# Three-layer graph attention with edge features, normalisation and log-softmax

A Trainium2 kernel in Tile, and a series of changes to it. Each change is traced through the code, then its result is given.

`main_path` walks edges in chunks of 512 for each of three layers, grouped into units of up to `LB` = 4 chunks that share one PSUM bank, each chunk owning 32 partitions. TensorE transposes edge features, adds a node mask to the scores and forms weighted sums; ScalarE does the exponentials and copies, VectorE the maxima and normalisation, and the SP queue loads features and query slices and stores partial sums to DRAM. Side work (`begin`, `keys`, `late`, `judge`, `finish`, `pick`) is written as generators, mostly stepped once per chunk by `advance()` or `go_on()`, so their yields fix its place in code order. Tracked accesses supply the semaphores and the tile pools supply the slots, while `manual_schedule` is given all five engines. `judge()` sets `irregular`, which selects `general_path` when the graph does not suit the fast path.

## The inputs

The reference program's inputs, by name, type and shape:

~~~text
x: float32 [6250, 64]
src: int32 [206250]
dst: int32 [206250]
edge_attr_64: float32 [206250, 64]
L0_gnn_Wq: float32 [3, 64, 64]
L0_gnn_bq: float32 [3, 64]
L0_gnn_Wk: float32 [3, 64, 64]
L0_gnn_bk: float32 [3, 64]
L0_gnn_Wv: float32 [3, 64, 64]
L0_gnn_bv: float32 [3, 64]
L0_gnn_We: float32 [3, 64, 64]
L0_gnn_Ws: float32 [3, 64, 64]
L0_gnn_bs: float32 [3, 64]
L0_gnn_ln_gamma: float32 [2, 64]
L0_gnn_ln_beta: float32 [2, 64]
~~~

## The kernel

This version passes the check below. Parts that the changes do not touch are left out, as marked.

~~~python
from contextlib import ExitStack
import concourse.bass as bass
import concourse.tile as tile
from concourse import mybir
from concourse.bass import ds
from concourse.masks import make_identity
from concourse._compat import with_exitstack
F32 = mybir.dt.float32
I32 = mybir.dt.int32
BF16 = mybir.dt.bfloat16
AF = mybir.ActivationFunctionType
ALU = mybir.AluOpType
AX = mybir.AxisListType
ENG = mybir.EngineType
P = 128
D = 64
L = 3
T = 4
CH = T * P
BIG = 1.0e30
M_INIT = -1.0e20
NONE = 1.0e6
EPS = 1e-5
W = 32
BITS = 5
FAR = 2.0**100
GS = 4
LB = 4
FB = 5
KB = 8
PAUSES = (0, 3, 4)
LEAD = 3
@with_exitstack
def general_path(
    ctx: ExitStack,
    tc: tile.TileContext,
    x: bass.AP,
    src: bass.AP,
    dst: bass.AP,
    ea: bass.AP,
# ... lines 41 to 52 left out
):
    nc = tc.nc
    N = out.shape[0]
    NB = x.shape[0] // P
    NC = dst.shape[0]
    GS = 4
    groups = [(g, min(GS, NB - g)) for g in range(0, NB, GS)]
    J = -(-NC * NB // P)
    const = ctx.enter_context(tc.tile_pool(name="const", bufs=1))
    dram = ctx.enter_context(tc.tile_pool(name="dram", bufs=1, space=bass.MemoryType.DRAM))
    state = ctx.enter_context(tc.tile_pool(name="state", bufs=1))
    psum = ctx.enter_context(tc.tile_pool(name="psum", bufs=2, space=bass.MemoryType.PSUM))
    def ps(tag):
        return psum.tile([P, 512], F32, tag=tag, name=f"ps_{tag}")
    ident = const.tile([P, P], F32, name="ident")
    make_identity(nc, ident)
    wcat = const.tile([D, L, 3 * D], F32, name="wcat")
    bcat = const.tile([P, L, 3 * D], F32, name="bcat")
# ... lines 71 to 74 left out
    wq = const.tile([D, L, D], F32, name="wq")
    nc.sync.dma_start(wq, Wq.rearrange("l i o -> i l o"))
    bqT = const.tile([D, L], F32, name="bqT")
    with nc.allow_non_contiguous_dma(reason="three columns"):
        nc.scalar.dma_start(bqT, bq.rearrange("l o -> o l"))
    we = const.tile([D, L, D], F32, name="we")
    nc.sync.dma_start(we, We.rearrange("l i o -> i l o"))
    ev = const.tile([P, L, D], F32, name="ev")
    nc.sync.dma_start(ev[D:P], We.rearrange("l i o -> i l o"))
    eq = const.tile([D, L, P], F32, name="eq")
    pw = ps("a")
    for i in range(L):
        nc.vector.tensor_copy(ev[:D, i, :], ident[:D, :D])
        nc.vector.tensor_copy(eq[:, i, :D], ident[:D, :D])
        nc.tensor.transpose(pw[:D, i * D : (i + 1) * D], we[:, i, :], ident[:D, :D])
        nc.vector.tensor_copy(eq[:, i, D:], pw[:D, i * D : (i + 1) * D])
    gb = const.tile([P, L - 1, 2, D], F32, name="gb")
    nc.scalar.dma_start(gb[:, :, 0, :], gamma.partition_broadcast(P))
    nc.scalar.dma_start(gb[:, :, 1, :], beta.partition_broadcast(P))
    eps = const.tile([P, 1], F32, name="eps")
    nc.vector.memset(eps, EPS)
    src_sb = const.tile([P, NC * T], I32, name="src_sb")
    nc.scalar.dma_start(src_sb, src)
    y = state.tile([P, NB, D], F32, name="y")
    nc.sync.dma_start(y, x.rearrange("(b p) d -> p b d", p=P))
    sk = state.tile([P, NB, D], F32, name="sk")
    qq = state.tile([P, NB * P], F32, name="qq")
    acc = state.tile([P, NB * P], F32, name="acc")
    meta = state.tile([P, NB, 3], F32, name="meta")
    pairs = dram.tile([P * J, 2], I32, name="pairs")
    n_pairs = const.tile([1, 1], I32, name="n_pairs")
    with tc.tile_pool(name="plan", bufs=1) as plan:
        NK = -(-NC // P)
        rows = plan.tile([P, NK, CH], I32, name="rows")
        first = plan.tile([P, NK], F32, name="first")
        last = plan.tile([P, NK], F32, name="last")
# ... lines 111 to 118 left out
        base = plan.tile([P, NB], F32, name="base")
        nc.gpsimd.iota(base, pattern=[[P, NB]], base=0, channel_multiplier=0, allow_small_or_imprecise_dtypes=True)
        chunk = plan.tile([P, NK], F32, name="chunk")
        nc.gpsimd.iota(chunk, pattern=[[P, NK]], base=0, channel_multiplier=1, allow_small_or_imprecise_dtypes=True)
        c_lo = plan.tile([P, NK], F32, name="c_lo")
        nc.vector.tensor_scalar(c_lo, chunk, -NONE, None, ALU.add)
        c_hi = plan.tile([P, NK], F32, name="c_hi")
        nc.vector.tensor_scalar(c_hi, chunk, 1.0, None, ALU.add)
        p_lo, p_hi = ps("a"), ps("s")
        for k in range(NK):
            has = plan.tile([P, NB], F32, tag="has", bufs=2, name="has")
            nc.vector.tensor_scalar(has, base, first[:, k : k + 1], None, ALU.is_gt)
            nc.vector.scalar_tensor_tensor(has, base, last[:, k : k + 1], has, ALU.is_le, ALU.mult)
            for col, p in ((c_lo, p_lo), (c_hi, p_hi)):
                m = plan.tile([P, NB], F32, tag="m", bufs=4, name="m")
                nc.vector.tensor_scalar(m, has, col[:, k : k + 1], None, ALU.mult)
                nc.tensor.transpose(p[:NB, k * P : (k + 1) * P], m, ident)
        span = plan.tile([NB, 3], F32, name="span")
# ... lines 137 to 141 left out
        ones = plan.tile([NB, P], F32, name="ones")
        nc.vector.memset(ones, 1.0)
        spread = plan.tile([NB, 2, P], F32, name="spread")
        nc.vector.tensor_scalar(spread[:, 0, :], ones, span[:, 0:1], None, ALU.mult)
        nc.vector.tensor_scalar(spread[:, 1, :], ones, span[:, 2:3], None, ALU.mult)
        upto = plan.tile([NB, NB], F32, name="upto")
# ... lines 148 to 154 left out
        end = plan.tile([P, NB], F32, name="end")
        nc.vector.tensor_copy(end, p_end[:, :NB])
        shift = plan.tile([P, NB], F32, name="shift")
        nc.vector.tensor_copy(shift, p_first[:, :NB])
        step = plan.tile([P, NB], F32, name="step")
# ... lines 160 to 162 left out
        pair = plan.tile([P, J], F32, name="pair")
        nc.gpsimd.iota(pair, pattern=[[1, J]], base=0, channel_multiplier=J, allow_small_or_imprecise_dtypes=True)
        of_b = plan.tile([P, J], F32, name="of_b")
        nc.vector.memset(of_b, 0.0)
        of_c = plan.tile([P, J], F32, name="of_c")
        nc.vector.tensor_scalar(of_c, pair, shift[:, 0:1], None, ALU.add)
        for b in range(NB - 1):
            past = plan.tile([P, J], F32, tag="past", bufs=2, name="past")
# ... lines 171 to 173 left out
        both = plan.tile([P, J, 2], I32, name="both")
# ... lines 175 to 187 left out
    def norm(pool, t, i):
        stat = pool.tile([P, NB], F32, tag="stat", name="stat", bufs=2)
        sq = pool.tile([P, NB, D], F32, tag="sq", name="sq", bufs=1)
# ... lines 191 to 194 left out
        var = pool.tile([P, NB], F32, tag="stat", name="var", bufs=2)
# ... lines 196 to 202 left out
    for layer in range(L):
        table = dram.tile([NB * P, 2 * D], F32, name=f"table{layer}")
        with tc.tile_pool(name=f"node{layer}", bufs=2) as work:
            for g, n in groups:
# ... lines 207 to 209 left out
                xT = work.tile([D, GS * P], F32, name="xT")
# ... lines 211 to 213 left out
                qT = work.tile([D, GS * P], F32, name="qT")
# ... lines 215 to 218 left out
                kv = work.tile([P, GS, 2 * D], F32, name="kv")
# ... lines 220 to 237 left out
        with tc.tile_pool(name=f"ahead{layer}", bufs=1) as ahead, tc.tile_pool(name=f"edge{layer}", bufs=2) as work:
# ... lines 239 to 260 left out
            def attend(pipe, iv, loaded):
# ... lines 262 to 269 left out
                cur = work.tile([P, 3], F32, name="cur", bufs=3)
                nc.vector.tensor_copy(cur, meta[:, ds(b, 1), :])
                q = work.tile([P, P], F32, name="q", bufs=3)
# ... lines 273 to 276 left out
                featT = work.tile([P, CH], F32, name="featT")
# ... lines 278 to 280 left out
                score = work.tile([P, CH], F32, name="score")
                nc.vector.tensor_scalar(score, to, cur[:, 0:1], -BIG, ALU.not_equal, ALU.mult)
                new = work.tile([P, 2], F32, name="new", bufs=3)
# ... lines 284 to 293 left out
                neg = work.tile([P, 1], F32, name="neg", bufs=3)
                nc.vector.tensor_scalar(neg, new[:, 0:1], -1.0, None, ALU.mult)
                keep = work.tile([P, 1], F32, name="keep", bufs=3)
                nc.scalar.activation(keep, cur[:, 1:2], AF.Exp, bias=neg)
                total_p = work.tile([P, 1], F32, name="total_p", bufs=3)
                prob = work.tile([P, CH], F32, name="prob")
# ... lines 300 to 303 left out
                probT = work.tile([P, CH], F32, name="probT")
# ... lines 305 to 317 left out
        with tc.tile_pool(name=f"post{layer}", bufs=2) as work:
            inv = work.tile([P, NB], F32, name="inv", bufs=1)
            nc.vector.tensor_scalar(inv, meta[:, :, 2], 1.0e-30, None, ALU.max)
            nc.vector.reciprocal(inv, inv)
            for g, n in groups:
                w = work.tile([P, GS, P], F32, name="w")
# ... lines 324 to 332 left out
                wT = work.tile([P, GS * P], F32, name="wT")
# ... lines 334 to 348 left out
    with tc.tile_pool(name="end", bufs=1) as work:
        x0 = work.tile([P, NB, D], F32, name="x0")
        nc.sync.dma_start(x0, x.rearrange("(b p) d -> p b d", p=P))
        top = work.tile([P, NB], F32, name="top")
        nc.vector.tensor_reduce(top, y, AX.X, ALU.max)
        nc.vector.tensor_tensor(y, y, top.unsqueeze(2).to_broadcast([P, NB, D]), ALU.subtract)
        ex = work.tile([P, NB, D], F32, name="ex")
        nc.scalar.activation(ex, y, AF.Exp)
        lse = work.tile([P, NB], F32, name="lse")
# ... lines 358 to 387 left out
):
    nc = tc.nc
    N = out.shape[0]
    NB = x.shape[0] // P
    NC = dst.shape[0]
    NK = -(-NC // P)
    R = P + 2
# ... lines 395 to 408 left out
    const = ctx.enter_context(tc.tile_pool(name="const", bufs=1))
    dram = ctx.enter_context(tc.tile_pool(name="dram", bufs=1, space=bass.MemoryType.DRAM))
    state = ctx.enter_context(tc.tile_pool(name="state", bufs=1))
    psum = ctx.enter_context(tc.tile_pool(name="psum", bufs=2, space=bass.MemoryType.PSUM))
    inputs = ctx.enter_context(tc.tile_pool(name="inputs", bufs=2))
    picks = ctx.enter_context(tc.tile_pool(name="picks", bufs=2))
    feats = ctx.enter_context(tc.tile_pool(name="feats", bufs=FB))
    tos = ctx.enter_context(tc.tile_pool(name="tos", bufs=3))
    turns = ctx.enter_context(tc.tile_pool(name="turns", bufs=1))
    ahead = ctx.enter_context(tc.tile_pool(name="ahead", bufs=3))
    work = ctx.enter_context(tc.tile_pool(name="work", bufs=2))
    small = ctx.enter_context(tc.tile_pool(name="small", bufs=3))
    nodes = ctx.enter_context(tc.tile_pool(name="nodes", bufs=2))
    def ps(tag):
        return psum.tile([P, 512], F32, tag=tag, name=f"ps_{tag}", bufs=1 if tag in "gx" else 2)
    xins = [inputs.tile([P, NB, D], F32, name="xin")]
    start = inputs.tile([P, NB, D], F32, name="xin").rearrange("p b d -> p (b d)")
    def picked(layer, k):
        return batches[k][1] == LB and (layer or k >= LEAD)
    xts = [x] + [dram.tile([NB * P, D], F32, name=f"x{i}") for i in range(1, L)]
    HEAD = FB * LB * T
    src_a = const.tile([P, HEAD], I32, name="src_a")
    nc.sync.dma_start(src_a, src[:, :HEAD])
    src_b = const.tile([P, NC * T], I32, name="src_b")
    loaded = {}
    def fetch(layer, k):
        c0, m = batches[k]
        feat = feats.tile([P, LB, T, 2 * D], F32, name="feat")
        nc.sync.dma_start(
            feat[:, :m, :, D:].rearrange("p c t d -> p (c t) d"),
            ea[c0 : c0 + m].rearrange("c (t p) d -> p (c t) d", p=P),
        )
        loaded[layer, k] = feat
# ... lines 442 to 456 left out
    ident = const.tile([P, P], F32, name="ident")
    make_identity(nc, ident)
    count = const.tile([P, 1], F32, name="count")
    nc.gpsimd.iota(count, pattern=[[0, 1]], base=0, channel_multiplier=1, allow_small_or_imprecise_dtypes=True)
    assert NK * CH + 2 * NC <= NB * D
    rows = [start[:, k * CH : (k + 1) * CH].bitcast(I32) for k in range(NK)]
    for k in range(NK):
        n = min(P, NC - k * P)
        nc.sync.dma_start(rows[k][:n, :], dst[k * P : k * P + n, :])
    ke = const.tile([D, 2, L, D], F32, name="ke")
    nc.scalar.dma_start(ke[:, 0], Wk.rearrange("l i o -> i l o"))
    nc.scalar.dma_start(ke[:, 1], We.rearrange("l i o -> i l o"))
    wq = const.tile([D, L, D], F32, name="wq")
    nc.scalar.dma_start(wq, Wq.rearrange("l i o -> i l o"))
    bqT = const.tile([D, L], F32, name="bqT")
    bkT = const.tile([D, L], F32, name="bkT")
# ... lines 473 to 475 left out
    ws = const.tile([D, L, D], F32, name="ws")
    nc.scalar.dma_start(ws, Ws.rearrange("l i o -> i l o"))
    sb = const.tile([P, L, D], F32, name="sb")
    nc.scalar.dma_start(sb, bs.partition_broadcast(P))
    def rows_of(g, n):
        y = nodes.tile([P, GS, D], F32, name="xr")[:, :n]
        nc.sync.dma_start(y, x[g * P : (g + n) * P, :].rearrange("(j p) d -> p j d", p=P))
        return y
    def enter(b0, b1):
        nc.sync.dma_start(xins[0][:, b0:b1], x[b0 * P : b1 * P, :].rearrange("(j p) d -> p j d", p=P))
    enter(0, GS)
    enter(GS, 2 * GS)
# ... lines 488 to 492 left out
    spans = dram.tile([NK * P, 2], F32, name="spans")
    places = dram.tile([NC, BITS + 1, CH], BF16, name="places")
    base = const.tile([1, NC], I32, name="base")
    ends = turns.tile([1, NC, 2], F32, name="ends")
    span = const.tile([P, NK, 2], F32, name="span")
    tables = [dram.tile([(NB + 1) * P, R], F32, name=f"part{h}") for h in range(2)]
    empty = const.tile([P, R], F32, name="empty")
    qq = state.tile([P, (NB + 1) * P], F32, name="qq")
    sk = state.tile([P, NB, D + 1], F32, name="sk")
    eps = const.tile([P, 1], F32, name="eps")
    def locate(k):
        n = min(P, NC - k * P)
        place = turns.tile([P, CH], F32, name="place")
        nc.vector.tensor_scalar(place[:n], rows[k][:n], float(N), span[:n, k, 0:1], ALU.min, ALU.subtract)
        bits = turns.tile([P, BITS + 1, CH], BF16, name="bits")
        nc.vector.memset(bits[:, BITS, :], 1.0)
        for b in reversed(range(BITS)):
            nc.vector.tensor_scalar(bits[:n, b, :], place[:n], 2.0**b, None, ALU.is_ge)
            if b:
                nc.vector.scalar_tensor_tensor(place[:n], bits[:n, b, :], -(2.0**b), place[:n], ALU.mult, ALU.add)
            yield
        nc.sync.dma_start(places[k * P : k * P + n], bits[:n])
    own = const.tile([P, 1], F32, name="own")
    nc.vector.tensor_copy(own, count)
    bit = const.tile([P, BITS + 1], F32, name="bit")
    for b in (6, 5) + tuple(reversed(range(BITS))):
        h = bit[:, min(b, BITS) : min(b, BITS) + 1]
        nc.vector.tensor_scalar(h, own, 2.0**b, None, ALU.is_ge)
# ... lines 521 to 524 left out
    code = const.tile([P, LB * (BITS + 1)], F32, name="code")
    nc.vector.memset(code, 0.0)
    for j in range(LB):
        nc.vector.tensor_copy(
            code[j * W : (j + 1) * W, j * (BITS + 1) : (j + 1) * (BITS + 1)], bit[j * W : (j + 1) * W, :]
        )
    pc = ps("a")
    nc.tensor.transpose(pc[: LB * (BITS + 1), :P], code, ident)
    codeT = const.tile([LB * (BITS + 1), P], BF16, name="codeT")
    nc.vector.tensor_scalar(codeT, pc[: LB * (BITS + 1), :P], FAR, None, ALU.mult)
    nc.vector.memset(eps, EPS)
    nc.vector.memset(empty, 0.0)
# ... lines 537 to 548 left out
    eq = const.tile([D, L, P], F32, name="eq")
    def widen(i):
        pw = ps("a")
        for h in range(2):
            nc.tensor.transpose(pw[:D, h * D : (h + 1) * D], ke[:, h, i, :], ident[:D, :D])
        nc.vector.tensor_copy(eq[:, i, :], pw[:D, :P])
    def judge():
        for _ in range(8):
            yield
        first, last = ends[:, :, 0], ends[:, :, 1]
        need = start[0:1, NK * CH : NK * CH + NC]
        nc.vector.memset(need, 0.0)
        for (g, n), c in zip(groups, done):
            if c < NC:
                nc.vector.memset(need[:, c:], float((g + n) * P))
                yield
        have = start[0:1, NK * CH + NC : NK * CH + 2 * NC]
        nc.vector.memset(have, float((GS - 1) * P))
        for k in range(2, len(groups) + 1):
            nodes_ready = (groups[k][0] - 1) * P if k < len(groups) else NB * P
            nc.vector.memset(have[:, 6 + k - 2 :], float(nodes_ready))
            yield
        odd = turns.tile([1, 4, NC], BF16, name="odd")
        nc.vector.memset(odd, 0.0)
        nc.vector.tensor_tensor(odd[:, 0, :], last, first, ALU.subtract)
        nc.vector.tensor_scalar(odd[:, 0, :], odd[:, 0, :], float(W), None, ALU.is_ge)
        yield
        if NC > 2:
            nc.vector.tensor_tensor(odd[:, 1, : NC - 2], last[:, : NC - 2], first[:, 2:], ALU.is_ge)
        nc.vector.tensor_tensor(odd[:, 2, :], need, first, ALU.is_gt)
        yield
        nc.vector.tensor_tensor(odd[:, 3, :], first, have, ALU.is_gt)
        worst = turns.tile([1, 1], F32, name="worst")
        nc.vector.tensor_reduce(worst, odd.rearrange("o k c -> o (k c)"), AX.X, ALU.max)
        nc.vector.tensor_copy(irregular, worst)
    ve = const.tile([P, L, D], F32, name="ve")
    bvb = const.tile([P, L, D], F32, name="bvb")
    gb = const.tile([P, L - 1, 2, D], F32, name="gb")
    NT = NC // LB
    NH = -(-NB // KB)
    steps = [P * 2**b for b in range((NB - 1).bit_length())]
    LOW = KB.bit_length() - 1
    assert NT <= P
    key = const.tile([P, NT], F32, name="key")
    keyT = const.tile([NT, P], F32, name="keyT")
    which = const.tile([P, NT, KB], F32, name="which")
    rank = const.tile([P, NH], F32, name="rank")
    nc.gpsimd.iota(rank, pattern=[[P, NH]], base=0, channel_multiplier=1, allow_small_or_imprecise_dtypes=True)
    def keys():
        nc.scalar.dma_start(src_b, src)
        yield
        nc.vector.tensor_copy(key, src_b[:, LB * T - 1 : NT * LB * T : LB * T])
        low = turns.tile([P, NT], F32, name="low")
        h = turns.tile([P, 3, NT], F32, name="bits_of")
        nc.vector.memset(low, 0.0)
        for b in reversed(range(len(steps))):
            nc.vector.tensor_scalar(h[:, 0], key, float(steps[b]), None, ALU.is_ge)
            nc.vector.scalar_tensor_tensor(key, h[:, 0], -float(steps[b]), key, ALU.mult, ALU.add)
            if b < LOW:
                nc.vector.scalar_tensor_tensor(low, h[:, 0], 2.0**b, low, ALU.mult, ALU.add)
            elif b == len(steps) - 1:
                nc.vector.tensor_scalar(h[:, 1], h[:, 0], float(steps[b - LOW]), None, ALU.mult)
            else:
                nc.vector.scalar_tensor_tensor(h[:, 1], h[:, 0], float(steps[b - LOW]), h[:, 1], ALU.mult, ALU.add)
            yield
        if len(steps) > LOW:
            nc.vector.tensor_tensor(key, key, h[:, 1], ALU.add)
        for b in range(KB):
            nc.vector.tensor_scalar(which[:, :, b], low, float(b), None, ALU.is_equal)
        yield
        pt = ps("p")
        nc.tensor.transpose(pt[:NT, :P], key, ident)
        nc.vector.tensor_copy(keyT, pt[:NT, :P])
    def pick(layer, k):
        pk = ps("p")
        nc.tensor.matmul(pk[:, :P], ident[:NT, k : k + 1].to_broadcast([NT, P]), keyT, start=True, stop=True)
        hot = picks.tile([P, NH, P], F32, name="hot", bufs=1)
        for h in range(NH):
            nc.vector.tensor_scalar(hot[:, h, :], pk[:, :P], rank[:, h : h + 1], None, ALU.is_equal)
        yield
        px = ps("x").rearrange("p (b d) -> p b d", b=KB)
        for h in range(NH):
            b0, b1 = h * KB, min((h + 1) * KB, NB)
            nc.tensor.matmul(
                px[:, : b1 - b0, :].rearrange("p b d -> p (b d)"),
                hot[:, h, :],
                xins[layer][:, b0:b1, :].rearrange("p b d -> p (b d)"),
                start=(h == 0),
                stop=(h == NH - 1),
            )
            if h in PAUSES:
                yield
        rows = picks.tile([P, KB, D], F32, name="rows_of_b", bufs=1)
        nc.vector.tensor_tensor(rows, px, which[:, k, :].unsqueeze(2).to_broadcast([P, KB, D]), ALU.mult)
        nc.vector.tensor_reduce(
            loaded[layer, k][:, LB - 1, T - 1, :D], rows.rearrange("p b d -> p d b"), AX.X, ALU.add
        )
    def late():
        for g, n in groups + [(NB, 1)]:
# ... lines 648 to 650 left out
                    empty.unsqueeze(1).to_broadcast([P, n, R]),
                )
            if g == 0:
                nc.scalar.dma_start(ve[:D], Wv.rearrange("l i o -> i l o"))
                nc.scalar.dma_start(ve[D:P], We.rearrange("l i o -> i l o"))
                nc.scalar.dma_start(bvb, bv.partition_broadcast(P))
                nc.scalar.dma_start(gb[:, :, 0, :], gamma.partition_broadcast(P))
                nc.scalar.dma_start(gb[:, :, 1, :], beta.partition_broadcast(P))
            elif g // GS < L:
                widen(g // GS)
            yield
        for k in range(1, NK):
            yield from locate(k)
    def project(layer, g, n, y):
        pt = ps("a")
        for j in range(n):
            nc.tensor.transpose(pt[:D, j * P : (j + 1) * P], y[:, j, :], ident)
        xT = nodes.tile([D, GS * P], F32, name="xT")
        nc.vector.tensor_copy(xT[:, : n * P], pt[:D, : n * P])
        yield
        pq = ps("s")
        nc.tensor.matmul(pq[:D, : n * P], wq[:, layer, :], xT[:, : n * P], start=True, stop=True)
        qT = nodes.tile([D, GS * P], F32, name="qT")
        nc.scalar.activation(qT[:, : n * P], pq[:D, : n * P], AF.Identity, bias=bqT[:, layer : layer + 1])
        yield
        pe = ps("p")
        nc.tensor.matmul(pe[:, : n * P], eq[:, layer, :], qT[:, : n * P], start=True, stop=True)
        nc.scalar.activation(qq[:, g * P : (g + n) * P], pe[:, : n * P], AF.Copy, scale=D**-0.5)
        pk = ps("g")[:, : n * (D + 1)].rearrange("p (j c) -> p j c", j=n)
        for j in range(n):
            nc.tensor.matmul(pk[:, j, :D], xT[:, j * P : (j + 1) * P], ws[:, layer, :], start=True, stop=True)
            nc.tensor.matmul(
                pk[:, j, D:], qT[:, j * P : (j + 1) * P], bkT[:, layer : layer + 1], start=True, stop=True
            )
        nc.vector.tensor_tensor(
            sk[:, g : g + n, :D], pk[:, :, :D], sb[:, layer : layer + 1, :].to_broadcast([P, n, D]), ALU.add
        )
        nc.vector.tensor_scalar(sk[:, g : g + n, D], pk[:, :, D], D**-0.5, None, ALU.mult)
    def begin(g, n):
        yield from project(0, g, n, xins[0][:, g : g + n])
    def norm(t, n, i):
        stat = small.tile([P, GS, nc.vector.BN_STATS_DIM], F32, name="stat")
        mv = small.tile([P, GS, nc.vector.BN_AGGR_DIM], F32, name="mv")
# ... lines 694 to 697 left out
        dev = small.tile([P, GS], F32, name="dev")[:, :n]
        nc.scalar.activation(dev, mv[:, :n, 1], AF.Sqrt, bias=eps)
        yield
        nc.vector.reciprocal(dev, dev)
        for j in range(n):
            nc.vector.tensor_scalar(
                t[:, j, :], t[:, j, :], mv[:, j, 0:1], dev[:, j : j + 1], ALU.subtract, ALU.mult
            )
        if i is not None:
            for k, op in ((0, ALU.mult), (1, ALU.add)):
                nc.vector.tensor_tensor(t, t, gb[:, i, k : k + 1, :].to_broadcast([P, n, D]), op)
    def finish(layer, g, n):
        at_end = g + n == NB
        both = nodes.tile([P, 2, GS, R], F32, name="both")
# ... lines 712 to 715 left out
        xr = rows_of(g, n) if layer == L - 1 else None
        yield
        mm = small.tile([P, 2, GS], F32, name="mm")[:, :, :n]
        qb = sk[:, g : g + n, D].unsqueeze(1).to_broadcast([P, 2, n])
        nc.vector.tensor_tensor(mm, qb, both[:, :, :n, P], ALU.subtract)
        top = small.tile([P, GS], F32, name="top")[:, :n]
        nc.vector.tensor_tensor(top, mm[:, 0], mm[:, 1], ALU.max)
        nc.vector.tensor_tensor(mm, mm, top.unsqueeze(1).to_broadcast([P, 2, n]), ALU.subtract)
        nc.scalar.activation(mm, mm, AF.Exp)
        if at_end and layer < L - 1:
            nc.scalar.preload_act_table(AF.Sqrt)
        yield
        w = nodes.tile([P, 2, GS, P], F32, name="w", bufs=1)
        nc.vector.tensor_tensor(
            w[:, :, :n, :], both[:, :, :n, :P], mm.unsqueeze(3).to_broadcast([P, 2, n, P]), ALU.mult
        )
        nc.vector.tensor_tensor(w[:, 0, :n], w[:, 0, :n], w[:, 1, :n], ALU.add)
        yield
        pt = ps("a")
        for j in range(n):
            nc.tensor.transpose(pt[:, j * P : (j + 1) * P], w[:, 0, j, :], ident)
        wT = nodes.tile([P, GS * P], F32, name="wT")
        nc.scalar.copy(wT[:, : n * P], pt[:, : n * P])
        el = small.tile([P, 2, GS], F32, name="el")[:, :, :n]
        nc.vector.tensor_tensor(el, mm, both[:, :, :n, P + 1], ALU.mult)
        inv = small.tile([P, GS], F32, name="inv")
        has = small.tile([P, GS], F32, name="has")[:, :n]
# ... lines 743 to 746 left out
        vb = nodes.tile([P, GS, D], F32, name="vb")[:, :n]
# ... lines 748 to 753 left out
        nc.vector.tensor_tensor(vb, vb, sk[:, g : g + n, :D], ALU.add)
        yield
        po = ps("g")[:, : n * D].rearrange("p (j d) -> p j d", d=D)
        for j in range(n):
            nc.tensor.matmul(po[:, j, :], wT[:, j * P : (j + 1) * P], ve[:, layer, :], start=True, stop=True)
        if layer < L - 1:
            if g == 0:
                xins.append(inputs.tile([P, NB, D], F32, name="xin"))
            y = xins[layer + 1][:, g : g + n]
        else:
            y = nodes.tile([P, GS, D], F32, name="y")[:, :n]
# ... lines 765 to 769 left out
        if layer < L - 1:
            yield from norm(y, n, layer)
            nc.sync.dma_start(
                xts[layer + 1][g * P : (g + n) * P, :].rearrange("(j p) d -> p j d", p=P), y
            )
            written.add((layer, g))
            yield
            yield from project(layer + 1, g, n, y)
            return
        top = small.tile([P, GS], F32, name="high")[:, :n]
        nc.vector.tensor_reduce(top, y, AX.X, ALU.max)
        nc.vector.tensor_tensor(y, y, top.unsqueeze(2).to_broadcast([P, n, D]), ALU.subtract)
        ex = nodes.tile([P, GS, D], F32, name="ex")[:, :n]
# ... lines 783 to 785 left out
        nc.vector.tensor_tensor(y, y, xr, ALU.add)
        yield
        lse = small.tile([P, GS], F32, name="lse")
        nc.vector.tensor_reduce(lse[:, :n], ex, AX.X, ALU.add)
        nc.scalar.activation(lse[:, :n], lse[:, :n], AF.Ln)
        if at_end:
            nc.scalar.preload_act_table(AF.Sqrt)
        yield
        for j in range(n):
            nc.vector.tensor_scalar(y[:, j, :], y[:, j, :], lse[:, j : j + 1], None, ALU.subtract)
        yield from norm(y, n, None)
        full = min(n, N // P - g)
        if full:
# ... lines 799 to 803 left out
    def advance():
        for g in list(active):
            if next(g, active) is active:
                active.remove(g)
    class Unit:
        def __init__(self, layer, c, m):
            self.layer, self.c, self.m = layer, c, m
            self.b = []
            self.featT = []
            self.q = ahead.tile([P, LB, W], F32, name="q")
            self.to = tos.tile([LB * (BITS + 1), CH], BF16, name="to")
            nc.sync.dma_start(
                self.to[: m * (BITS + 1), :], places[c : c + m].rearrange("c b e -> (c b) e")
            )
        def ask(self, j):
            c = self.c + j
            b = nc.values_load(
                base[0:1, c : c + 1],
                engines=(ENG.SP,),
                min_val=0,
                max_val=NB * P,
                skip_runtime_bounds_check_because="the least of a chunk's nodes, NB*128 at most",
            )
            self.b.append(b)
            nc.sync.dma_start(self.q[:, j, :], qq[:, ds(b, W)])
        def feat(self, j):
            c = self.c + j
            return loaded[self.layer, c // LB][:, c % LB]
        def turn(self, j):
            featT = work.tile([P, CH], F32, name="featT", bufs=LB + 2)
            self.featT.append(featT)
            pt = ps("a")
            for t in range(T):
                nc.tensor.transpose(pt[:, t * P : (t + 1) * P], self.feat(j)[:, t, :], ident)
            nc.scalar.copy(featT, pt)
        def mask(self):
            self.p_s = ps("s")
            k, n = self.m * (BITS + 1), self.m * W
            nc.tensor.matmul(self.p_s[:n], codeT[:k, :n], self.to[:k, :], start=True, stop=False)
        def scores(self):
            n = self.m * W
            for j in range(self.m):
                nc.tensor.matmul(
                    self.p_s[j * W : (j + 1) * W, :], self.q[:, j, :], self.featT[j], start=False, stop=True
                )
            self.part = work.tile([P, R], F32, name="part", bufs=4)
            top = small.tile([P, 1], F32, name="most")
            nc.vector.tensor_reduce(top[:n], self.p_s[:n], AX.X, ALU.max)
            neg = self.part[:n, P : P + 1]
            nc.vector.tensor_scalar(neg, top[:n], -1.0, -M_INIT, ALU.mult, ALU.min)
            self.prob = work.tile([P, CH], F32, name="prob")
            nc.scalar.activation(
                self.prob[:n], self.p_s[:n], AF.Exp, bias=neg, accum_out=self.part[:n, P + 1 : P + 2]
            )
        def weights(self):
            n = self.m * W
            p_t = ps("p").rearrange("p (t n) -> p t n", t=T)
            for t in range(T):
                nc.tensor.transpose(p_t[:, t, :n], self.prob[:n, t * P : (t + 1) * P], ident[:n, :n])
            self.probT = work.tile([P, T, P], F32, name="probT")
            nc.vector.tensor_copy(self.probT[:, :, :n], p_t[:, :, :n])
        def sums(self):
            p_g = ps("g")
            for t in range(T):
                for j in range(self.m):
                    nc.tensor.matmul(
                        p_g[j * W : (j + 1) * W, :P],
                        self.probT[:, t, j * W : (j + 1) * W],
                        self.feat(j)[:, t, :],
                        start=(t == 0),
                        stop=(t == T - 1),
                    )
            n = self.m * W
            nc.scalar.copy(self.part[:n, :P], p_g[:n, :P])
        def store(self):
            for j, b in enumerate(self.b):
                nc.sync.dma_start(
                    tables[(self.c + j) % 2][ds(b, W), :], self.part[j * W : (j + 1) * W, :]
                )
    widen(0)
    first = begin(*groups[0])
    next(first)
    rest = locate(0)
    next(rest), next(rest)
    next(first)
    next(rest), next(rest)
    for _ in first:
        pass
    for _ in rest:
        pass
    nc.vector.tensor_copy(base, ends[:, :, 0])
    active.append(begin(*groups[1]))
    active.append(keys())
    active.append(late())
    active.append(judge())
    advance()
    waiting = [begin(g, n) for g, n in groups[2:]]
    NQ = 3
    chunks = {}
    def ask(layer, c):
        u, j = unit_of[c]
        if j == 0:
            chunks[layer, u] = Unit(layer, *units[u])
        chunks[layer, u].ask(j)
    def begin_layer(layer):
        for c in range(NQ):
            ask(layer, c)
    begin_layer(0)
    picking = []
    def go_on():
        for g in list(picking):
            if next(g, picking) is picking:
                picking.remove(g)
    for layer in range(L):
        todo = list(zip(done, groups))
        if picked(layer, 0):
            for _ in pick(layer, 0):
                pass
        for i in range(NC):
            u, j = unit_of[i]
            if i % LB == 1 and i // LB + 1 < len(batches) and picked(layer, i // LB + 1):
                picking.append(pick(layer, i // LB + 1))
            if i % LB == 0 and i // LB >= 2:
                k = i // LB - 2 + FB
                if k < len(batches):
                    fetch(layer, k)
                    gather(layer, k)
                elif layer + 1 < L and k - len(batches) < FB:
                    fetch(layer + 1, k - len(batches))
            if i + NQ < NC:
                ask(layer, i + NQ)
            if i == NC - 1 and layer + 1 < L:
                begin_layer(layer + 1)
            ended = [None] + [
                chunks[layer, unit_of[i - k][0]] if i >= k and unit_of[i - k][0] != unit_of[i - k + 1][0] else None
                for k in (1, 2, 3)
            ]
# ... lines 941 to 945 left out
                ended[1].mask()
                ended[1].scores()
            this = chunks[layer, u]
            assert not (picking and i == NC - 1)
            if i == NC - 1:
                if ended[2]:
                    ended[2].sums()
                if ended[1]:
                    ended[1].weights()
                this.mask()
            go_on()
            this.turn(j)
            if ended[3]:
                ended[3].store()
            while todo and todo[0][0] < NC and i >= sum(units[unit_of[todo[0][0] - 1][0]]) + 2:
                active.append(finish(layer, *todo.pop(0)[1]))
            if waiting:
                active.append(waiting.pop(0))
            advance()
            if i >= NC - 9:
# ... lines 966 to 977 left out
        while todo:
            active.append(finish(layer, *todo.pop(0)[1]))
        if layer + 1 < L:
            while not all((layer, g) in written for g, n in groups):
                advance()
            for k in range(FB):
                if (layer + 1, k) not in loaded:
                    fetch(layer + 1, k)
                gather(layer + 1, k)
# ... lines 987 to 989 left out
def kernel_body(tc: tile.TileContext, *args):
    nc = tc.nc
    with tc.tile_pool(name="flag", bufs=1) as pool:
        irregular = pool.tile([1, 1], I32, name="irregular")
        with tc.manual_schedule(engines={ENG.PE, ENG.DVE, ENG.Activation, ENG.SP, ENG.Pool}):
            main_path(tc, *args, irregular)
        flag = nc.values_load(irregular[0:1, 0:1], min_val=0, max_val=1, skip_runtime_bounds_check_because="a comparison")
        with tc.If(flag > 0):
            general_path(tc, *args)
_W = ["Wq", "bq", "Wk", "bk", "Wv", "bv", "We", "Ws", "bs", "ln_gamma", "ln_beta"]
def kernel(**inputs):
    import numpy as np
    import concourse.bacc as bacc
    from concourse.bass_utils import run_bass_kernel_spmd
    x, src, dst, ea = (np.asarray(inputs[n]) for n in ("x", "src", "dst", "edge_attr_64"))
    N, E = x.shape[0], src.shape[0]
    NP, NC = -(-N // P) * P, -(-E // CH)
    EP = NC * CH
    arrays = {
        "x": np.concatenate([x, np.zeros((NP - N, D), x.dtype)]),
        "src": np.ascontiguousarray(
            np.concatenate([src, np.zeros(EP - E, src.dtype)]).reshape(NC, T, P).transpose(2, 0, 1).reshape(P, NC * T)
        ),
        "dst": np.concatenate([dst, np.full(EP - E, NP, dst.dtype)]).reshape(NC, CH),
        "ea": np.concatenate([ea, np.zeros((EP - E, D), ea.dtype)]).reshape(NC, CH, D),
    }
    for n in _W:
        arrays[n] = np.ascontiguousarray(inputs[f"L0_gnn_{n}"])
    arrays = {f"in_{n}": a for n, a in arrays.items()}
    nc = bacc.Bacc("TRN2", target_bir_lowering=False, num_devices=1)
    args = [nc.dram_tensor(n, a.shape, mybir.dt.from_np(a.dtype), kind="ExternalInput").ap() for n, a in arrays.items()]
    args.append(nc.dram_tensor("out_0", (N, D), F32, kind="ExternalOutput").ap())
# ... lines 1022 to 1026 left out
~~~

## The check

Each version is built for the chip and then run in the instruction-level simulator with its race detector on. The run must end, and the outputs must be finite and agree with the reference within bounds. A version can fail by a data race (a PSUM bank conflict among them), a semaphore race, a deadlock, NaN or inf, wrong values, a read of memory that it has not written, or a refusal by the build. The simulator fills memory that was never written with NaN and refuses most reads of bytes that still belong to an earlier tile. Tile gives a tile its slot at its first write; tiles of one tag take their slots in the order in which the code first writes them, while other ready work may be reordered; a deadlock over slots is found when the kernel is built.

## Change 1, to the kernel above

~~~diff
--- before.py
+++ after.py
@@ -28,7 +28,7 @@
 LB = 4
 FB = 5
 KB = 8
-PAUSES = (0, 3, 4)
+PAUSES = (3, 4)
 LEAD = 3
 @with_exitstack
 def general_path(
@@ -623,7 +623,7 @@
         pk = ps("p")
         nc.tensor.matmul(pk[:, :P], ident[:NT, k : k + 1].to_broadcast([NT, P]), keyT, start=True, stop=True)
         hot = picks.tile([P, NH, P], F32, name="hot", bufs=1)
-        for h in range(NH):
+        for h in reversed(range(NH)):
             nc.vector.tensor_scalar(hot[:, h, :], pk[:, :P], rank[:, h : h + 1], None, ALU.is_equal)
         yield
         px = ps("x").rearrange("p (b d) -> p b d", b=KB)
@@ -833,16 +833,20 @@
             featT = work.tile([P, CH], F32, name="featT", bufs=LB + 2)
             self.featT.append(featT)
             pt = ps("a")
+            if self.c + j < NC - 1:
+                every = self.feat(j).rearrange("p t (h d) -> p (t h) d", h=2)[:, :, 0]
+                nc.tensor.matmul(pt[: 2 * T, 0:1], every, ident[:, 0:1], start=True, stop=True)
             for t in range(T):
                 nc.tensor.transpose(pt[:, t * P : (t + 1) * P], self.feat(j)[:, t, :], ident)
             nc.scalar.copy(featT, pt)
         def mask(self):
             self.p_s = ps("s")
             k, n = self.m * (BITS + 1), self.m * W
+            nc.tensor.matmul(self.p_s[: self.m, 0:1], self.q[:, : self.m, 0], ident[:, 0:1], start=True, stop=True)
             nc.tensor.matmul(self.p_s[:n], codeT[:k, :n], self.to[:k, :], start=True, stop=False)
         def scores(self):
             n = self.m * W
-            for j in range(self.m):
+            for j in reversed(range(self.m)):
                 nc.tensor.matmul(
                     self.p_s[j * W : (j + 1) * W, :], self.q[:, j, :], self.featT[j], start=False, stop=True
                 )
~~~

The change drops a pause from `PAUSES`, reverses the `hot` and score loops, and adds a one-column matmul ahead of the transposes in `turn` and of the `codeT` matmul in `mask`. Two things are to be checked: whether everything the added matmuls read from `self.feat(j)` and `self.q` has been written by then, and whether their columns in `pt` and `self.p_s` are overwritten, not accumulated onto.

`every` takes column 0 of both halves of the T = 4 tiles: eight columns. The four transposes behind it read `self.feat(j)[:, t, :]` whole, so the matmul needs no byte that they do not. The cell `pick` writes for batch k comes late: its generator joins `picking` at i = 4(k-1)+1 and now has at most three yields, so it ends by i = 4k, and `turn` reaches that chunk at 4k+3. `ask` runs `NQ` = 3 chunks ahead, so all m slices of `self.q` are requested before `mask`, and reads wait for their DMAs.

In `pt` the matmul leaves an [8, 1] result in column 0. By the Trainium skill's PSUM page, PSUM writes land in issue order; the t = 0 transpose then covers columns 0 to 127. `pt` is a recycled bank, so the kernel already relies on transposes that overwrite.

In `self.p_s` the `codeT` matmul has `start=True` over m*32 partitions and 512 columns, so it replaces column 0. Reversed scores accumulate in separate 32-partition quadrants; reversed `hot` writes fill separate slices.

Verdict: it passes the check.

Result: the version passed the check.

## Change 2, to the kernel above

~~~diff
--- before.py
+++ after.py
@@ -553,8 +553,6 @@
             nc.tensor.transpose(pw[:D, h * D : (h + 1) * D], ke[:, h, i, :], ident[:D, :D])
         nc.vector.tensor_copy(eq[:, i, :], pw[:D, :P])
     def judge():
-        for _ in range(8):
-            yield
         first, last = ends[:, :, 0], ends[:, :, 1]
         need = start[0:1, NK * CH : NK * CH + NC]
         nc.vector.memset(need, 0.0)
~~~

The change removes the eight empty yields at the head of `judge()`, so its vector work starts at the first `advance()` that reaches it. Two things are to be checked: whether `ends` is complete before `judge()` first reads it, and whether the `need` and `have` columns of `start` lie apart from the `rows` that `locate(k)` still has to read.

`nc.vector.tensor_copy(base, ends[:, :, 0])` stands above `active.append(judge())`, so in code order the vector engine has already consumed the first of each pair in `ends` when `judge()` takes `first` and `last`. The tile is [1, NC, 2], a pair per chunk, and each read is made to wait for the writes traced before it. The eight removed yields had no instruction between them. Everything else `judge()` computes on, `need`, `have` and `odd`, it first fills by its own memsets. Starting sooner leaves it no unwritten operand.

`rows[k]` is `start[:, k * CH : (k + 1) * CH]`, so the rows end at column NK*CH. `need` takes the next NC columns and `have` the NC after those, inside the tile by `assert NK * CH + 2 * NC <= NB * D`. A later `locate(k)` finds its rows untouched.

`odd` and `worst` have tags of their own in `turns`, apart from `place`, `bits`, `low` and `bits_of`. The uses of `start` in `judge()` move earlier and those in `locate` stay, so its `inputs` slot is released no later.

Verdict: it passes the check.

Result: the version passed the check.

## Change 3, on top of change 1

~~~diff
--- before.py
+++ after.py
@@ -913,20 +913,10 @@
         for c in range(NQ):
             ask(layer, c)
     begin_layer(0)
-    picking = []
-    def go_on():
-        for g in list(picking):
-            if next(g, picking) is picking:
-                picking.remove(g)
     for layer in range(L):
         todo = list(zip(done, groups))
-        if picked(layer, 0):
-            for _ in pick(layer, 0):
-                pass
         for i in range(NC):
             u, j = unit_of[i]
-            if i % LB == 1 and i // LB + 1 < len(batches) and picked(layer, i // LB + 1):
-                picking.append(pick(layer, i // LB + 1))
             if i % LB == 0 and i // LB >= 2:
                 k = i // LB - 2 + FB
                 if k < len(batches):
@@ -950,14 +940,12 @@
                 ended[1].mask()
                 ended[1].scores()
             this = chunks[layer, u]
-            assert not (picking and i == NC - 1)
             if i == NC - 1:
                 if ended[2]:
                     ended[2].sums()
                 if ended[1]:
                     ended[1].weights()
                 this.mask()
-            go_on()
             this.turn(j)
             if ended[3]:
                 ended[3].store()
~~~

The change removes every call of `pick()`, with `picking`, `go_on()` and the assertion on them, and leaves `keys()` and `gather` as they are. Two things are to be checked: whether `[:, LB - 1, T - 1, :D]` of each `loaded` tile is written by something else before `turn` reads it, and whether the `xin` slots are still released in a workable order without the reads in `pick()`.

`fetch` fills only `feat[:, :m, :, D:]`. For the other half of the last tile of a batch, `keys()` extracts `src_b[:, LB * T - 1 : NT * LB * T : LB * T]`, one source index per partition and batch. `pick` turns it into a one-hot matmul over `xins[layer]` and stores the row in `loaded[layer, k][:, LB - 1, T - 1, :D]`. That cell is `pick`'s to produce wherever `picked` holds, and `gather`, whose body is left out, is unchanged: had it filled that cell too, `pick` would have served no purpose. In layer 0 this begins at k = `LEAD` = 3, chunk 15. There `turn` reads the cell, first through `every` and then through the t = 3 transpose: 64 floats on each of 128 partitions that nobody stored.

The `xin` slots lose only readers. `start` is released as before, since its uses in `judge()` and `locate` stay as they were, and `xins[0]` is free sooner, so `xins[1]` and `xins[2]` can still take these two slots.

The slots therefore work, but `turn` reads a `feat` tile that is partly unwritten. A chip would transpose leftover bytes into the scores.

Verdict: it reads memory that it has not written, or goes out of bounds.

Result: the version read memory that it had not written, or went out of bounds.

~~~text
RuntimeError: Attempt to read data for sbuf tensor feat_283 (id: 22) accessed memory that's partially uninitialized
~~~

## Change 4, to the kernel above

~~~diff
--- before.py
+++ after.py
@@ -916,6 +916,8 @@
                 picking.remove(g)
     for layer in range(L):
         todo = list(zip(done, groups))
+        if layer + 1 < L:
+            xins.append(inputs.tile([P, NB, D], F32, name="xin"))
         if picked(layer, 0):
             for _ in pick(layer, 0):
                 pass
~~~

The change appends a new `xin` tile to `xins` at the start of each layer but the last, while `finish` still appends one at its first group. Two things are to be checked: whether `xins[layer + 1]` in `finish` and `xins[layer]` in `pick` name the same written tile, and whether the tiles in `xins` that are never written leave both slots of `inputs` free.

At the start of layer 0 the list is `xins[0]` plus the new tile, index 1. `finish(0, ...)` at g == 0 appends index 2, but its `y` is `xins[layer + 1]`, index 1, and later groups use the same index. `while not all((layer, g) in written for g, n in groups)` holds layer 1 back until every group of layer 0 has passed that append. Layer 1 then appends index 3 and its first `finish` index 4, while `y` is index 2. `pick(1, k)` reads index 1 and `pick(2, k)` index 2, exactly the tiles that `finish` filled.

Indices 3 and 4 are never written. A tile takes its slot at its first write, so those two hold none. The written `xin` tiles remain four: `start` and `xins[0]`, then `xins[1]`, then `xins[2]`.

With bufs=2, `xins[1]` needs one of the first two slots and `xins[2]` the next to come free. No read or write of any of the four moved, and `assert not (picking and i == NC - 1)` keeps layer 0's picks out of layer 1, so each slot is released where it was.

Verdict: it passes the check.

Result: the version passed the check.
